# A change to a kernel

A Trainium2 kernel in Tile for eight cores. Each change is traced through the code before it is run; then its result is given, and at the end why.

## The inputs

From the reference program:

~~~python
kernel_name = 'mk_flamingo_gated_d1_seqx_r4_92af99'
~~~

The reference program's inputs, by name, type and shape, before any split over the cores:

~~~text
x: bfloat16 [4, 512, 512]
ctx_2048: bfloat16 [4, 512, 512]
g_xattn: bfloat16 [1]
g_ffn: bfloat16 [1]
L0_xattn_Wq: bfloat16 [512, 512]
L0_xattn_bq: bfloat16 [512]
L0_xattn_Wk: bfloat16 [512, 512]
L0_xattn_bk: bfloat16 [512]
L0_xattn_Wv: bfloat16 [512, 512]
L0_xattn_bv: bfloat16 [512]
L0_xattn_Wo: bfloat16 [512, 512]
L0_xattn_bo: bfloat16 [512]
L0_ffn_weight: bfloat16 [512, 512]
L0_ffn_scale_weight: bfloat16 [512]
L0_ffn_bias: bfloat16 [512]
~~~

## The kernel

This version passes the check below.

~~~python
import concourse.bass as bass
import concourse.tile as tile
from concourse import mybir
from concourse.replica_groups import get_cc_xor_peer_info
BF = mybir.dt.bfloat16
F32 = mybir.dt.float32
ALU = mybir.AluOpType
ACTF = mybir.ActivationFunctionType
AX = mybir.AxisListType
GROUP = [list(range(8))]
ALL8 = ("core_a", "core_b", "hbm")
ORDER = (
    "warm:p warm:p t_k:p warm:p warm:p tc0:p tc1:p warm:p e_k:v bv1:p g_k:g t_q:p cT0b:v t_v:p bv0:p bq1:p st0:v "
    "cT0a:a bq0:p e_q:a wos:g bk0:p e_v:a cT1a:v ag0:v ln0:a cT1b:a g_q:g g_v:g rs0:a masks:g st1:v ag1:v t_o:p "
    "g1:g g2:a wf6:v xn0:v bk1:p ln1:a g3:a e_o:v mk0:p rs1:a wfag:v kn0a:v tx0:p g4:a mk1:p kn0b:a xT0b:v xn1:v "
    "xT0a:a mq0:p kn1b:a tx1:p mask0:p kT1b:v mv0:p kT0a:v qn0b:a kT0b:v kn1a:v qn0a:v xT1b:a kT1a:v qT0a:v "
    "qT0b:v xT1a:a sc0:p vn0b:v mx0:v mq1:p vn0a:a em0:p qn1a:a vT0a:v vT0b:v qn1b:a pr0a:a vP0:v qT1b:v qT1a:v "
    "nm1:g mv1:p pr0b:a nm0:g mask1:p g_o:g vn1a:a sc1:p tg:g pT0a:v pT0b:v vn1b:v sm0a:p sm0b:p wfmm:p vT1a:v "
    "scf:g ls0b:a mx1:v pv0:p wfc:a vT1b:v em1:p ls0a:a sk1a:p rc0b:a pr1a:a sk0a:p vP1:v gsel:g mu0b:v wfn:g "
    "sk1b:p pT1a:v pr1b:a pT1b:v sk0b:p wfs:g bo0a:p rc0a:a t_f:p mu0a:v bo0b:p an0:v e_f:a bo1a:p sm1a:p sm1b:p "
    "ls1a:a ls1b:a bo1b:p pv1:p rc1a:a rc1b:a ta0:p aT0a:v mu1a:v aT0b:a mo0a:p mu1b:v g_f:g an1:v mo0b:p s20a:v "
    "rb0a:a ta1:p tr0a:p rb0b:a aT1b:a s20b:v rT0a:a aT1a:v bf0a:p a20:v tr0b:p l20:a rf0a:a rT0b:v mo1a:p mf0a:p "
    "r20:a mo1b:p bf0b:p s21a:v rb1a:a y0a:v s21b:v rb1b:a rf0b:v mf0b:p tr1a:p tr1b:p bf1b:p rT1b:a bf1a:p y0b:v "
    "rT1a:v a21:v l21:a rf1b:v rf1a:v r21:a mf1a:p y1a:v mf1b:p y1b:v "
).split()
BANKS = (
    "mps ps_k psv1 r1a",
    "psc0 psq0 r0b",
    "ps_f psa1 psc1 psk1 pv1",
    "f0b ps_q psk0 r0a s0 sm0",
    "f1b ps_o ps_v psx0 psx1 r1b",
    "f1a psa0 psr0a psr1b psv0 pv0",
    "f0a psq1 psr0b psr1a s1 sm1",
    "warm",
)
def input_shard_spec():
    return {
        "x": (("core_a", "core_b"), "hbm", None),
        "ctx_2048": (("core_a", "core_b"), "hbm", None),
        "L0_xattn_Wq": (ALL8, None),
        "L0_xattn_Wk": (ALL8, None),
        "L0_xattn_Wv": (ALL8, None),
        "L0_xattn_Wo": (ALL8, None),
        "L0_ffn_weight": (ALL8, None),
        "L0_ffn_scale_weight": (ALL8,),
    }
def kernel(tc, ins, outs):
    nc = tc.nc
    ET = mybir.EngineType
    out = outs[0]
    with (
        tc.sbuf_pool(name="const", bufs=1) as cst,
        tc.psum_pool(name="psum", bufs=1) as pps,
    ):
        x_flat = ins["x"][:, :, :].flatten_outer_dims().rearrange("(t p) d -> p t d", p=128)
        c_flat = ins["ctx_2048"][:, :, :].flatten_outer_dims().rearrange("(t p) d -> p t d", p=128)
        ctx = cst.tile([128, 2, 512], BF, name="ctx")
        xs = cst.tile([128, 2, 512], BF, name="xs")
        wkeys = {"k": "L0_xattn_Wk", "q": "L0_xattn_Wq", "v": "L0_xattn_Wv", "o": "L0_xattn_Wo", "f": "L0_ffn_weight"}
        wn = {k: cst.tile([128, 256], BF, name="wn_" + k) for k in wkeys}
        gg = cst.tile([128, 2], BF, name="gg")
        scr = cst.tile([128, 1], BF, name="scr")
        bias = {k: cst.tile([128, 512], BF, name="bias_" + k) for k in "kqv"}
        bias2 = cst.tile([128, 512], BF, name="bias2")
        wT = {k: cst.tile([128, 8, 256], BF, name="wT_" + k) for k in wkeys}
        PIECES = ("0a", "0b", "1a", "1b")
        recv = {x: cst.tile([128, 8, 256], BF, name="recv" + x) for x in PIECES}
        shared = [wT[k][:] for k in wkeys] + [recv[x][:] for x in PIECES]
        with tc.collective(replica_groups=GROUP, shared_outs=shared, sems=13) as cc, tc.manual_schedule():
            def load_w(k):
                nc.sync.dma_start(out=wn[k][:], in_=ins[wkeys[k]][:, :].rearrange("o (h f) -> h o f", h=2))
            load_w("k")
            nc.sync.dma_start(out=ctx[:], in_=c_flat)
            nc.sync.dma_start(out=xs[:], in_=x_flat)
            for k in "qvof":
                load_w(k)
            nc.sync.dma_start(out=scr[:], in_=ins["L0_ffn_scale_weight"][:].unsqueeze(0).unsqueeze(2)
                              .broadcast_to([2, 64, 1]))
            zero = cst.tile([128, 512], BF, name="zero")
            ident = cst.tile([128, 128], BF, name="ident")
            mL = cst.tile([128, 4, 2, 16], BF, name="mL")
            mR = cst.tile([128, 16, 2, 16], BF, name="mR")
            epsv = cst.tile([128, 1], F32, name="epsv")
            onev = cst.tile([128, 1], F32, name="onev")
            negid = cst.tile([128, 128], BF, name="negid")
            blk1 = cst.tile([128, 128], BF, name="blk1")
            halves = cst.tile([128, 128], F32, name="halves")
            nc.vector.memset(zero[:], 0.0)
            nc.vector.memset(ident[:], 0.0)
            for b in bias.values():
                nc.vector.memset(b[:], 0.0)
            nc.vector.memset(mL[:], 0.0)
            nc.vector.memset(mR[:], 0.0)
            nc.vector.memset(bias2[:], 0.0)
            nc.vector.memset(epsv[:], 1e-5)
            nc.vector.memset(onev[:], 1.0)
            nc.vector.memset(blk1[:], 0.0)
            for r in range(4):
                nc.vector.memset(blk1[32 * r:32 * r + 32, 32 * r:32 * r + 32], 1.0)
            nc.gpsimd.affine_select(out=ident[:], in_=ident[:], compare_op=ALU.not_equal, fill=1.0,
                                    base=0, pattern=[[-1, 128]], channel_multiplier=1)
            for k in "kqv":
                nc.gpsimd.dma_start(out=bias[k][0:1, :], in_=ins["L0_xattn_b" + k][:].unsqueeze(0))
            for i, k in enumerate(("L0_xattn_bo", "L0_ffn_bias")):
                nc.sync.dma_start(out=bias2[i:i + 1, :], in_=ins[k][:].unsqueeze(0))
            for i, k in enumerate(("g_xattn", "g_ffn")):
                nc.sync.dma_start(out=gg[:, i:i + 1], in_=ins[k][:].unsqueeze(0).broadcast_to([128, 1]))
            nc.vector.tensor_scalar(negid[:], ident[:], -1.0, None, op0=ALU.mult)
            for h in range(2):
                nc.vector.tensor_add(halves[:, 64 * h:64 * h + 64], ident[:, 0:64], ident[:, 64:128])
            nc.vector.tensor_scalar(halves[:], halves[:], 0.5, None, op0=ALU.mult)
            nc.scalar.preload_act_table_set("natural_log_exp_and_others")
            bank_of = {n: b for b, names in enumerate(BANKS) for n in names.split()}
            ps, sb = {}, {}
            def psum(name, dtype=F32):
                if name not in ps:
                    ps[name] = pps.tile([128, 2048 // (4 if dtype is F32 else 2)], dtype, name="ps_" + name,
                                        offset=2048 * bank_of[name])
                return ps[name][:]
            def trans(name):
                return psum(name, BF)[:, 0:512]
            def T(name, shape=None, dtype=BF):
                if name not in sb:
                    sb[name] = cst.tile(shape, dtype, name="t_" + name)
                return sb[name]
            def copy(e, o, i, scale=None):
                if e == "a":
                    if scale is None:
                        nc.scalar.copy(o, i)
                    else:
                        nc.scalar.activation(o, i, ACTF.Copy, scale=scale)
                elif scale is None:
                    nc.vector.tensor_copy(o, i)
                else:
                    nc.vector.tensor_scalar(o, i, scale, None, op0=ALU.mult)
            def mm(o, lhsT, rhs, start=False, stop=False):
                nc.tensor.matmul(o, lhsT, rhs, start=start, stop=stop, skip_group_check=True)
            def half(h):
                return slice(256 * (h == "b"), 256 * (h == "b") + 256)
            mv = [cst.tile([128, 2], F32, name="mean_var%d" % t) for t in range(2)]
            rs = [cst.tile([128, 1], F32, name="rstd%d" % t) for t in range(2)]
            gm = cst.tile([128, 2], F32, name="gm")
            tg = cst.tile([128, 2], F32, name="tg")
            gsel = cst.tile([128, 2], BF, name="gsel")
            scf = cst.tile([128, 1], F32, name="scf")
            wst = cst.tile([128, 6], F32, name="wst")
            wmv = cst.tile([128, 2], F32, name="wmv")
            wmean = cst.tile([128, 1], F32, name="wmean")
            wshift = cst.tile([128, 1], F32, name="wshift")
            wos = cst.tile([128, 256], BF, name="wos")
            wfs = cst.tile([128, 256], BF, name="wfs")
            def wap(k, c):
                return wT[k][:].rearrange("p r (c o) -> p r c o", c=4)[:, :, (c % 2) * 2 + c // 2, :]
            def w_trans(k, e):
                src = wfs if k == "f" else wos if k == "o" else wn[k]
                o = psum("ps_" + k, BF)[:, 0:256]
                for c in range(2):
                    nc.tensor.transpose(o[:, c * 128:(c + 1) * 128], src[:, c * 128:(c + 1) * 128], ident[:])
            def w_copy(k, e):
                ws, i = T("ws_" + k, [128, 256]), psum("ps_" + k, BF)[:, 0:256]
                if k in "kqv":
                    copy(e, ws[:].rearrange("p (c d e) -> p c d e", c=4, e=2),
                         i.rearrange("p (c e d) -> p c d e", c=4, e=2))
                else:
                    copy(e, ws[:], i)
            def w_send(k, e):
                sem = cc.sems["kqvof".index(k)]
                n = cc.remote_dma_broadcast_einops(wT[k][:], T("ws_" + k)[:], remote_sem=sem, repeat="R p f -> S p R f")
                cc.wait_inc(sem, n, acquire=[wT[k][:]])
            def step_wos(e):
                (nc.gpsimd if e == "g" else nc.vector).tensor_copy(
                    wos[:].rearrange("p (a d e) -> p a d e", d=32, e=2),
                    wn["o"][:].rearrange("p (a e d) -> p a d e", d=32, e=2))
            def step_masks(e):
                nc.gpsimd.affine_select(out=mL[:], in_=mL[:], compare_op=ALU.not_equal, fill=1.0,
                                        base=0, pattern=[[0, 4], [-1, 2], [0, 16]], channel_multiplier=1)
                nc.gpsimd.affine_select(out=mR[:], in_=mR[:], compare_op=ALU.not_equal, fill=-1e30,
                                        base=-1, pattern=[[0, 16], [1, 2], [0, 16]], channel_multiplier=1)
            def step_warm(e):
                mm(psum("warm"), ident[:], zero[:], True, True)
            def step_g1(e):
                nc.gpsimd.tensor_scalar(gm[:], gg[:], 20.0, -20.0, op0=ALU.min, op1=ALU.max)
            def step_g2(e):
                nc.scalar.activation(gm[:], gm[:], ACTF.Exp, scale=2.0)
            def step_g3(e):
                nc.scalar.activation(gm[:], gm[:], ACTF.Ln, bias=onev[:])
            def step_g4(e):
                nc.scalar.activation(gm[:], gm[:], ACTF.Exp, scale=-1.0)
            def step_tg(e):
                nc.gpsimd.tensor_scalar(tg[:], gm[:], -2.0, 1.0, op0=ALU.mult, op1=ALU.add)
            def step_gsel(e):
                nc.gpsimd.tensor_mul(gsel[:], ident[:, 0:2], tg[:])
            def step_wf6(e):
                nc.vector.bn_stats(wst[:], wn["f"][:])
            def step_wfag(e):
                nc.vector.bn_aggr(wmv[:], wst[:])
            def step_wfmm(e):
                mm(psum("mps")[:, 0:1], halves[:], wmv[:, 0:1], True, True)
            def step_wfc(e):
                copy(e, wmean[:], psum("mps")[:, 0:1])
            def step_scf(e):
                nc.gpsimd.tensor_mul(scf[:], scr[:], tg[:, 1:2])
            def step_wfn(e):
                nc.gpsimd.tensor_scalar(wshift[:], wmean[:], scf[:], -1.0, op0=ALU.mult, op1=ALU.mult)
            def step_wfs(e):
                nc.gpsimd.tensor_scalar(wfs[:], wn["f"][:], scf[:], wshift[:], op0=ALU.mult, op1=ALU.add)
            def transposes(dst, src, cs):
                for c in cs:
                    nc.tensor.transpose(dst[:, c * 128:(c + 1) * 128], src[:, c * 128:(c + 1) * 128], ident[:])
            def step_tc(e, t):
                transposes(trans("psc%d" % t), ctx[:, t, :], range(4))
            def step_cT(e, t, h):
                copy(e, T("cT%d" % t, [128, 512])[:, half(h)], trans("psc%d" % t)[:, half(h)])
            def step_st(e, t):
                nc.vector.bn_stats(T("st%d" % t, [128, 6], F32)[:], xs[:, t, :])
            def step_ag(e, t):
                nc.vector.bn_aggr(mv[t][:], T("st%d" % t)[:])
            def step_ln(e, t):
                nc.scalar.activation(T("lv%d" % t, [128, 1], F32)[:], mv[t][:, 1:2], ACTF.Ln, bias=epsv[:])
            def step_rs(e, t):
                nc.scalar.activation(rs[t][:], T("lv%d" % t)[:], ACTF.Exp, scale=-0.5)
            def step_xn(e, t):
                nc.vector.tensor_scalar(T("xn%d" % t, [128, 512])[:], xs[:, t, :], mv[t][:, 0:1], rs[t][:],
                                        op0=ALU.subtract, op1=ALU.mult)
            def step_tx(e, t):
                transposes(trans("psx%d" % t), T("xn%d" % t), range(4))
            def step_xT(e, t, h):
                copy(e, T("xT%d" % t, [128, 512])[:, half(h)], trans("psx%d" % t)[:, half(h)])
            def proj_bias(k, e, t):
                mm(psum("ps%s%d" % (k, t)), ident[:, 0:1].broadcast_to([128, 128]),
                   bias[k][:].rearrange("p (a e d) -> p a d e", e=2, d=32), True)
            def proj(k, e, t):
                actT = T("%sT%d" % ("x" if k == "q" else "c", t))
                for c in range(4):
                    mm(psum("ps%s%d" % (k, t)), actT[:, c * 128:(c + 1) * 128], wap(k, c), False, c == 3)
            def proj_copy(k, e, t, h):
                copy(e, T("%sn%d" % (k, t), [128, 512])[:, half(h)], psum("ps%s%d" % (k, t))[:, half(h)])
            def to_heads(k, e, t, h):
                a = slice(4 * (h == "b"), 4 * (h == "b") + 4)
                o = T("%sh%d" % (k, t), [128, 512])
                nc.vector.transpose(o[:].bitcast(F32).rearrange("p (t a) -> p a t", a=8)[:, a, :],
                                    T("%sn%d" % (k, t))[:].bitcast(F32).rearrange("p (a d) -> p a d", d=32)[:, a, :])
            def step_vP(e, t):
                nc.vector.transpose(T("vP%d" % t, [128, 16, 32])[:],
                                    T("vh%d" % t)[:].rearrange("p (a t) -> p a t", t=32))
            def quads(body):
                for p in range(16):
                    for r in range(4):
                        body(p, slice(32 * r, 32 * r + 32))
            def step_mask(e, t):
                mm(psum("s%d" % t), mL[:].rearrange("p r t h -> p (r t h)"), mR[:].rearrange("p a t g -> p (a t g)"), True)
            def step_sc(e, t):
                s, q, k = psum("s%d" % t), T("qh%d" % t), T("kh%d" % t)
                quads(lambda p, rr: mm(s[rr, 32 * p:32 * p + 32], q[rr, 32 * p:32 * p + 32], k[rr, 32 * p:32 * p + 32],
                                       False, True))
            def step_mx(e, t):
                nc.vector.tensor_reduce(T("mx%d" % t, [128, 16])[:], psum("s%d" % t).rearrange("p (a c) -> p a c", c=32),
                                        axis=AX.X, op=ALU.max)
            def step_em(e, t):
                mm(psum("s%d" % t), negid[:], T("mx%d" % t)[:].unsqueeze(2).broadcast_to([128, 16, 32]), False, True)
            def step_pr(e, t, h):
                nc.scalar.activation(T("pr%d" % t, [128, 512])[:, half(h)].rearrange("p (a c e) -> p a e c", a=4, e=2),
                                     psum("s%d" % t)[:, half(h)].rearrange("p (a e c) -> p a e c", a=4, e=2), ACTF.Exp)
            def step_pT(e, t, h):
                nc.vector.transpose(T("pT%d" % t, [128, 512])[:, half(h)].bitcast(F32),
                                    T("pr%d" % t)[:, half(h)].bitcast(F32))
            def step_sm(e, t, h):
                mm(psum("sm%d" % t)[:, half(h)], blk1[:], T("pT%d" % t)[:, half(h)], True, True)
            def step_ls(e, t, h):
                nc.scalar.activation(T("ls%d" % t, [128, 512], F32)[:, half(h)], psum("sm%d" % t)[:, half(h)], ACTF.Ln)
            def step_rc(e, t, h):
                nc.scalar.activation(T("rc%d" % t, [128, 512], F32)[:, half(h)].rearrange("p (a e c) -> p a c e", a=4, e=2),
                                     T("ls%d" % t)[:, half(h)].rearrange("p (a c e) -> p a c e", a=4, e=2),
                                     ACTF.Exp, scale=-1.0)
            def step_pv(e, t):
                pv, v, p8 = psum("pv%d" % t), T("vP%d" % t), T("pT%d" % t)[:].rearrange("p (a c e) -> p a c e", a=8, e=2)
                quads(lambda p, rr: mm(pv[rr, 32 * p:32 * p + 32], v[rr, p, :], p8[rr, p // 2, :, p % 2], True, True))
            def step_mu(e, t, h):
                o = T("o%d" % t, [128, 8, 32, 2])
                ts = slice(16 * (h == "b"), 16 * (h == "b") + 16)
                nc.vector.tensor_mul(o[:, :, ts, :].rearrange("p a t e -> p t a e"),
                                     psum("pv%d" % t)[:, half(h)].rearrange("p (t a e) -> p t a e", a=8, e=2),
                                     T("rc%d" % t)[:, half(h)].rearrange("p (t a e) -> p t a e", a=8, e=2))
            def step_an(e, t):
                nc.vector.transpose(T("an%d" % t, [128, 512])[:].bitcast(F32),
                                    T("o%d" % t)[:].rearrange("p a t e -> p (a t e)").bitcast(F32))
            def step_ta(e, t):
                transposes(trans("psa%d" % t), T("an%d" % t), range(4))
            def step_aT(e, t, h):
                copy(e, T("aT%d" % t, [128, 512])[:, half(h)], trans("psa%d" % t)[:, half(h)], tg[:, 0:1])
            def step_nm(e, t):
                nc.gpsimd.tensor_scalar(T("nm%d" % t, [128, 1], F32)[:], mv[t][:, 0:1], -1.0, 1.0, op0=ALU.mult, op1=ALU.mult)
            def res(t, h):
                return psum("r%d%s" % (t, h))[:, 0:256]
            def step_sk(e, t, h):
                mm(res(t, h), ident[:], xs[:, t, half(h)], True)
            def step_bo(e, t, h):
                mm(res(t, h), gsel[:, 0:1].broadcast_to([128, 128]), bias2[:, half(h)])
            def step_mo(e, t, h):
                r = slice(4 * (h == "b"), 4 * (h == "b") + 4)
                for c in range(4):
                    mm(res(t, h), T("aT%d" % t)[:, c * 128:(c + 1) * 128], wap("o", c)[:, r, :], False, c == 3)
            def step_rb(e, t, h):
                o = T("rb%d" % t, [128, 512])[:, half(h)]
                if e == "a":
                    nc.scalar.activation(o, res(t, h), ACTF.Identity, bias=T("nm%d" % t)[:])
                else:
                    nc.vector.tensor_scalar(o, res(t, h), mv[t][:, 0:1], None, op0=ALU.subtract)
            def step_s2(e, t, h):
                nc.vector.bn_stats(T("s2%d" % t, [128, 2, 6], F32)[:, int(h == "b"), :], res(t, h))
            def step_a2(e, t):
                nc.vector.bn_aggr(T("mv2%d" % t, [128, 2], F32)[:], T("s2%d" % t)[:])
            def step_l2(e, t):
                nc.scalar.activation(T("lv2%d" % t, [128, 1], F32)[:], T("mv2%d" % t)[:, 1:2], ACTF.Ln, bias=epsv[:])
            def step_r2(e, t):
                nc.scalar.activation(T("rs2%d" % t, [128, 1], F32)[:], T("lv2%d" % t)[:], ACTF.Exp, scale=-0.5)
            def step_bf(e, t, h):
                mm(res(t, h), gsel[:, 1:2].broadcast_to([128, 128]), bias2[:, half(h)], False, True)
            def step_rf(e, t, h):
                copy(e, T("rf%d" % t, [128, 512], F32)[:, half(h)], res(t, h))
            def step_tr(e, t, h):
                o = trans("psr%d%s" % (t, h))
                transposes(o, T("rb%d" % t), (2, 3) if h == "b" else (0, 1))
            def step_rT(e, t, h):
                copy(e, T("rT%d" % t, [128, 512])[:, half(h)], trans("psr%d%s" % (t, h))[:, half(h)])
            def step_mf(e, t, h):
                r = slice(4 * (h == "b"), 4 * (h == "b") + 4)
                for c in range(4):
                    mm(psum("f%d%s" % (t, h))[:, 0:256], T("rT%d" % t)[:, c * 128:(c + 1) * 128], wap("f", c)[:, r, :],
                       c == 0, c == 3)
            def step_y(e, t, h):
                nc.vector.scalar_tensor_tensor(out=recv["%d%s" % (t, h)][:, 0, :], in0=psum("f%d%s" % (t, h))[:, 0:256],
                                               scalar=T("rs2%d" % t)[:], in1=T("rf%d" % t)[:, half(h)],
                                               op0=ALU.mult, op1=ALU.add)
            steps = dict((n[5:], f) for n, f in locals().items() if n.startswith("step_"))
            kinds = {"t_": w_trans, "e_": w_copy, "g_": w_send}
            finished = []
            for item in ORDER:
                n, e = item.split(":")
                if n[:2] in kinds:
                    kinds[n[:2]](n[2], e)
                elif n in steps:
                    steps[n](e)
                else:
                    h = n[-1] if n[-1] in "ab" else ""
                    n = n[:-1] if h else n
                    kind, t = n[:-1], int(n[-1])
                    args = (t, h) if h else (t,)
                    if kind in steps:
                        steps[kind](e, *args)
                    else:
                        {"b": proj_bias, "m": proj, "n": proj_copy, "T": to_heads}[
                            kind[0] if kind[0] in "bm" else kind[1]](kind[1] if kind[0] in "bm" else kind[0], e, *args)
                    if kind == "y":
                        finished.append("%d%s" % (t, h))
            ov = out[:, :, :].flatten_outer_dims().rearrange("(r t p) f -> t p r f", r=8, t=2)
            for i, x in enumerate(finished):
                buf, near, far = recv[x], cc.sems[5 + 2 * i], cc.sems[6 + 2 * i]
                for arm in tc.SwitchCoreId([ET.Pool, ET.SP]):
                    rank = arm.logical % 8
                    if rank:
                        peer = get_cc_xor_peer_info(arm.logical, rank, node_id_4=arm.node_id_4)
                        cc.remote_dma(buf[:, rank, :], buf[:, 0, :], remote_sem=near if rank < 4 else far,
                                      pid=peer.peer_pid, routing_id=peer.peer_routing_id,
                                      dma_engine_mask=peer.peer_dma_mask)
                    else:
                        for sem, lo, hi in ((near, 1, 4), (far, 4, 8)):
                            total = 0
                            for r in range(lo, hi):
                                peer = get_cc_xor_peer_info(arm.logical + r, r, node_id_4=arm.node_id_4)
                                total += bin(peer.peer_dma_mask).count("1")
                            cc.wait_inc(sem, total, acquire=[buf[:, lo:hi, :]])
                        for lo, hi in ((0, 4), (4, 8)):
                            nc.sync.dma_start(out=ov[int(x[0])][:, lo:hi, half(x[1])], in_=buf[:, lo:hi, :])
~~~

## The check

Each version is built for the chip and then run in the instruction-level simulator with its race detector on. The run must end, and the outputs must be finite and agree with the reference within bounds. A version can fail by a data race, a semaphore race, a deadlock, NaN or inf, wrong values, a read of memory that it has not written, or a refusal by the build. The simulator fills memory that was never written with NaN and refuses most reads of bytes that still belong to an earlier tile. Tile gives a tile its slot at its first write; tiles of one tag take their slots in the order in which the code first writes them, while other ready work may be reordered; a deadlock over slots is found when the kernel is built. The race detector takes semaphore waits and drains, with what follows from them, as order. Queue order serves between TensorE's matmuls and transposes, except in the row-tile case below; on another engine it does not order a compute instruction's write after an earlier compute instruction's read, whatever the distance. It also counts as data races, when nothing orders them, two engines on one PSUM bank and 32-partition quadrant, reads included; two matmuls from different row tiles of one tiling mode into one bank and quadrant; and two Pool instructions in which different Q7 cores both read or both write the same 16 partitions, the cores being counted from each operand's start partition. A wait on an engine's compute instruction covers its earlier compute instructions. Most reads of SBUF or PSUM bytes last written under another tensor's name are refused, padding included.

## Change 1, to the kernel above

~~~diff
--- before.py
+++ after.py
@@ -10,28 +10,30 @@
 GROUP = [list(range(8))]
 ALL8 = ("core_a", "core_b", "hbm")
 ORDER = (
-    "warm:p warm:p t_k:p warm:p warm:p tc0:p tc1:p warm:p e_k:v bv1:p g_k:g t_q:p cT0b:v t_v:p bv0:p bq1:p st0:v "
-    "cT0a:a bq0:p e_q:a wos:g bk0:p e_v:a cT1a:v ag0:v ln0:a cT1b:a g_q:g g_v:g rs0:a masks:g st1:v ag1:v t_o:p "
-    "g1:g g2:a wf6:v xn0:v bk1:p ln1:a g3:a e_o:v mk0:p rs1:a wfag:v kn0a:v tx0:p g4:a mk1:p kn0b:a xT0b:v xn1:v "
-    "xT0a:a mq0:p kn1b:a tx1:p mask0:p kT1b:v mv0:p kT0a:v qn0b:a kT0b:v kn1a:v qn0a:v xT1b:a kT1a:v qT0a:v "
-    "qT0b:v xT1a:a sc0:p vn0b:v mx0:v mq1:p vn0a:a em0:p qn1a:a vT0a:v vT0b:v qn1b:a pr0a:a vP0:v qT1b:v qT1a:v "
-    "nm1:g mv1:p pr0b:a nm0:g mask1:p g_o:g vn1a:a sc1:p tg:g pT0a:v pT0b:v vn1b:v sm0a:p sm0b:p wfmm:p vT1a:v "
-    "scf:g ls0b:a mx1:v pv0:p wfc:a vT1b:v em1:p ls0a:a sk1a:p rc0b:a pr1a:a sk0a:p vP1:v gsel:g mu0b:v wfn:g "
-    "sk1b:p pT1a:v pr1b:a pT1b:v sk0b:p wfs:g bo0a:p rc0a:a t_f:p mu0a:v bo0b:p an0:v e_f:a bo1a:p sm1a:p sm1b:p "
-    "ls1a:a ls1b:a bo1b:p pv1:p rc1a:a rc1b:a ta0:p aT0a:v mu1a:v aT0b:a mo0a:p mu1b:v g_f:g an1:v mo0b:p s20a:v "
-    "rb0a:a ta1:p tr0a:p rb0b:a aT1b:a s20b:v rT0a:a aT1a:v bf0a:p a20:v tr0b:p l20:a rf0a:a rT0b:v mo1a:p mf0a:p "
-    "r20:a mo1b:p bf0b:p s21a:v rb1a:a y0a:v s21b:v rb1b:a rf0b:v mf0b:p tr1a:p tr1b:p bf1b:p rT1b:a bf1a:p y0b:v "
-    "rT1a:v a21:v l21:a rf1b:v rf1a:v r21:a mf1a:p y1a:v mf1b:p y1b:v "
+    "warm:p warm:p t_k:p warm:p warm:p tc0a:p e_k:v cT0a:v g_k:g tc1a:p tc0b:p st0:v cT1a:a tc1b:p warm:p cT1b:a "
+    "ag0:v t_q:p masks:g wf6:v t_v:p mask0a:p e_q:a ln0:a mask1a:p cT0b:v wos:g Bv:p t_o:p wfag:v e_v:a Bk:p Bq:p "
+    "g_q:g nm0:g wfmm:p rs0:a mask0b:p Bev:a wfc:a e_o:v mask1b:p xn0:v g_v:g tx0b:p st1:v Bek:a g_o:g xT0b:a "
+    "mk0b:p ag1:v kn0b:v mk1b:p ln1:a mz:g kT0b:v nm1:g rs1:a mk0a:p tx0a:p Beq:a kn1b:v kT1b:v nmr1:g kn0a:v "
+    "g1:g g2:a kT0a:v xn1:g mk1a:p tx1b:p xT0a:a g3:a kn1a:v tx1a:p mq0b:p kT1a:v g4:a xT1b:a qn0b:v qT0b:v "
+    "xT1a:a mq0a:p qn0a:v qT0a:v tg:g mq1b:p mq1a:p qn1b:v qn1a:v sc0b:p sc0a:p mx0b:v mx0a:v mv0b:p em0b:p "
+    "bv1b:p scf:g em0a:p mv0a:p qT1b:v qT1a:v vn0b:v pr0b:a pT0b:v sc1a:p wfn:g vT0b:v vn0a:v pr0a:a sm0b:p "
+    "sc1b:p pT0a:v mv1b:p mx1a:v sm0a:p mx1b:v vT0a:v em1a:p em1b:p vP0b:v mv1a:p ls0b:a pv0b:p rc0b:a vP0a:v "
+    "vn1b:a wfs:g tb0:g tb1:g u0:g u1:g vT1b:v pr1a:a pr1b:a pT1b:v bv1a:p pT1a:v ls0a:a pv0a:p mu0b:v t_f:p "
+    "rc0a:a mu0a:v sm1b:p sm1a:p vn1a:a vT1a:v an0a:v an0b:v e_f:a ls1b:a ta0a:p ta0b:p ls1a:a rc1b:a vP1b:v "
+    "g_f:g vP1a:v pv1b:p pv1a:p rc1a:a aT0b:v aT0a:a w0:g w1:g mu1b:v mo0b:p mo0a:p mu1a:v an1b:v rf0a:a an1a:v "
+    "ta1a:p rb0b:v rb0a:v ta1b:p tr0b:p tr0a:p aT1b:v aT1a:a rT0b:a mo1b:p s20a:v s20b:v rT0a:a a20:v mf0b:p "
+    "rf0b:v l20:a rp0a:g rb1b:v r20:a mo1a:p y0b:v rf1b:a rb1a:v mf0a:p s21b:v tr1b:p y0a:v tr1a:p rf1a:a rp1b:g "
+    "rT1b:a s21a:v rT1a:a mf1b:p mf1a:p a21:v l21:a r21:a rp1a:g y1b:v y1a:v "
 ).split()
 BANKS = (
-    "mps ps_k psv1 r1a",
-    "psc0 psq0 r0b",
-    "ps_f psa1 psc1 psk1 pv1",
-    "f0b ps_q psk0 r0a s0 sm0",
-    "f1b ps_o ps_v psx0 psx1 r1b",
-    "f1a psa0 psr0a psr1b psv0 pv0",
-    "f0a psq1 psr0b psr1a s1 sm1",
-    "warm",
+    "mps ps_k ps_v psc1a psk0b psq1b psr0b psv0b psv1a psx0a psx1a r1a",
+    "ps_o ps_q psa1a psc0a pv0a pv1a s1b",
+    "psc0b s0b",
+    "f0b psBv psc1b psk0a psq0b psq1a psr0a psr1b psv1b psx0b pv1b r0a sm1a",
+    "pv0b s0a sm0b",
+    "f0a f1a psa0a r0b s1a sm1b warm",
+    "psBk psk1b psx1b",
+    "f1b psBq ps_f psa0b psa1b psk1a psq0a psr1a psv0a r1b sm0a",
 )
 def input_shard_spec():
     return {
@@ -60,8 +62,8 @@
         wn = {k: cst.tile([128, 256], BF, name="wn_" + k) for k in wkeys}
         gg = cst.tile([128, 2], BF, name="gg")
         scr = cst.tile([128, 1], BF, name="scr")
-        bias = {k: cst.tile([128, 512], BF, name="bias_" + k) for k in "kqv"}
-        bias2 = cst.tile([128, 512], BF, name="bias2")
+        rows = cst.tile([128, 512], BF, name="rows")
+        bof = cst.tile([128, 2, 512], BF, name="bof")
         wT = {k: cst.tile([128, 8, 256], BF, name="wT_" + k) for k in wkeys}
         PIECES = ("0a", "0b", "1a", "1b")
         recv = {x: cst.tile([128, 8, 256], BF, name="recv" + x) for x in PIECES}
@@ -72,10 +74,8 @@
             load_w("k")
             nc.sync.dma_start(out=ctx[:], in_=c_flat)
             nc.sync.dma_start(out=xs[:], in_=x_flat)
-            for k in "qvof":
-                load_w(k)
-            nc.sync.dma_start(out=scr[:], in_=ins["L0_ffn_scale_weight"][:].unsqueeze(0).unsqueeze(2)
-                              .broadcast_to([2, 64, 1]))
+            load_w("q")
+            load_w("v")
             zero = cst.tile([128, 512], BF, name="zero")
             ident = cst.tile([128, 128], BF, name="ident")
             mL = cst.tile([128, 4, 2, 16], BF, name="mL")
@@ -85,13 +85,17 @@
             negid = cst.tile([128, 128], BF, name="negid")
             blk1 = cst.tile([128, 128], BF, name="blk1")
             halves = cst.tile([128, 128], F32, name="halves")
+            nc.vector.memset(ident[:], 0.0)
+            nc.vector.memset(rows[:], 0.0)
+            for i, k in enumerate("kqv"):
+                nc.sync.dma_start(out=rows[i:i + 1, :], in_=ins["L0_xattn_b" + k][:].unsqueeze(0))
+            load_w("o")
+            load_w("f")
+            nc.sync.dma_start(out=scr[:], in_=ins["L0_ffn_scale_weight"][:].unsqueeze(0).unsqueeze(2)
+                              .broadcast_to([2, 64, 1]))
             nc.vector.memset(zero[:], 0.0)
-            nc.vector.memset(ident[:], 0.0)
-            for b in bias.values():
-                nc.vector.memset(b[:], 0.0)
             nc.vector.memset(mL[:], 0.0)
             nc.vector.memset(mR[:], 0.0)
-            nc.vector.memset(bias2[:], 0.0)
             nc.vector.memset(epsv[:], 1e-5)
             nc.vector.memset(onev[:], 1.0)
             nc.vector.memset(blk1[:], 0.0)
@@ -99,10 +103,6 @@
                 nc.vector.memset(blk1[32 * r:32 * r + 32, 32 * r:32 * r + 32], 1.0)
             nc.gpsimd.affine_select(out=ident[:], in_=ident[:], compare_op=ALU.not_equal, fill=1.0,
                                     base=0, pattern=[[-1, 128]], channel_multiplier=1)
-            for k in "kqv":
-                nc.gpsimd.dma_start(out=bias[k][0:1, :], in_=ins["L0_xattn_b" + k][:].unsqueeze(0))
-            for i, k in enumerate(("L0_xattn_bo", "L0_ffn_bias")):
-                nc.sync.dma_start(out=bias2[i:i + 1, :], in_=ins[k][:].unsqueeze(0))
             for i, k in enumerate(("g_xattn", "g_ffn")):
                 nc.sync.dma_start(out=gg[:, i:i + 1], in_=ins[k][:].unsqueeze(0).broadcast_to([128, 1]))
             nc.vector.tensor_scalar(negid[:], ident[:], -1.0, None, op0=ALU.mult)
@@ -141,7 +141,6 @@
             rs = [cst.tile([128, 1], F32, name="rstd%d" % t) for t in range(2)]
             gm = cst.tile([128, 2], F32, name="gm")
             tg = cst.tile([128, 2], F32, name="tg")
-            gsel = cst.tile([128, 2], BF, name="gsel")
             scf = cst.tile([128, 1], F32, name="scf")
             wst = cst.tile([128, 6], F32, name="wst")
             wmv = cst.tile([128, 2], F32, name="wmv")
@@ -188,8 +187,17 @@
                 nc.scalar.activation(gm[:], gm[:], ACTF.Exp, scale=-1.0)
             def step_tg(e):
                 nc.gpsimd.tensor_scalar(tg[:], gm[:], -2.0, 1.0, op0=ALU.mult, op1=ALU.add)
-            def step_gsel(e):
-                nc.gpsimd.tensor_mul(gsel[:], ident[:, 0:2], tg[:])
+            def step_mz(e):
+                for i, k in enumerate(("L0_xattn_bo", "L0_ffn_bias")):
+                    nc.gpsimd.memset(bof[:, i, 0:1], 0.0)
+                    nc.sync.dma_start(out=bof[:, i, :], in_=ins[k][:].unsqueeze(0).broadcast_to([128, 512]))
+            def heads_cols(ap):
+                return ap.rearrange("p (a e d) -> p a d e", e=2, d=32)
+            def step_B(e, k):
+                mm(psum("psB" + k), ident[:, "kqv".index(k):"kqv".index(k) + 1].broadcast_to([128, 128]),
+                   heads_cols(rows[:]), True, True)
+            def step_Be(e, k):
+                copy(e, T("bias_" + k, [128, 512], F32)[:], psum("psB" + k))
             def step_wf6(e):
                 nc.vector.bn_stats(wst[:], wn["f"][:])
             def step_wfag(e):
@@ -207,10 +215,12 @@
             def transposes(dst, src, cs):
                 for c in cs:
                     nc.tensor.transpose(dst[:, c * 128:(c + 1) * 128], src[:, c * 128:(c + 1) * 128], ident[:])
-            def step_tc(e, t):
-                transposes(trans("psc%d" % t), ctx[:, t, :], range(4))
+            def chunks(h):
+                return (2, 3) if h == "b" else (0, 1)
+            def step_tc(e, t, h):
+                transposes(trans("psc%d%s" % (t, h)), ctx[:, t, :], chunks(h))
             def step_cT(e, t, h):
-                copy(e, T("cT%d" % t, [128, 512])[:, half(h)], trans("psc%d" % t)[:, half(h)])
+                copy(e, T("cT%d" % t, [128, 512])[:, half(h)], trans("psc%d%s" % (t, h))[:, half(h)])
             def step_st(e, t):
                 nc.vector.bn_stats(T("st%d" % t, [128, 6], F32)[:], xs[:, t, :])
             def step_ag(e, t):
@@ -219,108 +229,133 @@
                 nc.scalar.activation(T("lv%d" % t, [128, 1], F32)[:], mv[t][:, 1:2], ACTF.Ln, bias=epsv[:])
             def step_rs(e, t):
                 nc.scalar.activation(rs[t][:], T("lv%d" % t)[:], ACTF.Exp, scale=-0.5)
+            def step_nmr(e, t):
+                nc.gpsimd.tensor_scalar(T("nmr%d" % t, [128, 1], F32)[:], mv[t][:, 0:1], rs[t][:], -1.0,
+                                        op0=ALU.mult, op1=ALU.mult)
             def step_xn(e, t):
-                nc.vector.tensor_scalar(T("xn%d" % t, [128, 512])[:], xs[:, t, :], mv[t][:, 0:1], rs[t][:],
-                                        op0=ALU.subtract, op1=ALU.mult)
-            def step_tx(e, t):
-                transposes(trans("psx%d" % t), T("xn%d" % t), range(4))
+                o = T("xn%d" % t, [128, 512])[:]
+                if e == "g":
+                    nc.gpsimd.tensor_scalar(o, xs[:, t, :], rs[t][:], T("nmr%d" % t)[:], op0=ALU.mult, op1=ALU.add)
+                else:
+                    nc.vector.tensor_scalar(o, xs[:, t, :], mv[t][:, 0:1], rs[t][:], op0=ALU.subtract, op1=ALU.mult)
+            def step_tx(e, t, h):
+                transposes(trans("psx%d%s" % (t, h)), T("xn%d" % t), chunks(h))
             def step_xT(e, t, h):
-                copy(e, T("xT%d" % t, [128, 512])[:, half(h)], trans("psx%d" % t)[:, half(h)])
-            def proj_bias(k, e, t):
-                mm(psum("ps%s%d" % (k, t)), ident[:, 0:1].broadcast_to([128, 128]),
-                   bias[k][:].rearrange("p (a e d) -> p a d e", e=2, d=32), True)
-            def proj(k, e, t):
+                copy(e, T("xT%d" % t, [128, 512])[:, half(h)], trans("psx%d%s" % (t, h))[:, half(h)])
+            def proj_bias(k, e, t, h):
+                x = "ps%s%d%s" % (k, t, h)
+                i = "kqv".index(k)
+                mm(psum(x)[:, 0:256], ident[:, i:i + 1].broadcast_to([128, 128]), heads_cols(rows[:, half(h)]), x not in open_)
+                open_.add(x)
+            def proj(k, e, t, h):
+                x = "ps%s%d%s" % (k, t, h)
                 actT = T("%sT%d" % ("x" if k == "q" else "c", t))
+                r = slice(4 * (h == "b"), 4 * (h == "b") + 4)
                 for c in range(4):
-                    mm(psum("ps%s%d" % (k, t)), actT[:, c * 128:(c + 1) * 128], wap(k, c), False, c == 3)
+                    mm(psum(x)[:, 0:256], actT[:, c * 128:(c + 1) * 128], wap(k, c)[:, r, :], c == 0 and x not in open_)
+                open_.add(x)
+            open_ = set()
             def proj_copy(k, e, t, h):
-                copy(e, T("%sn%d" % (k, t), [128, 512])[:, half(h)], psum("ps%s%d" % (k, t))[:, half(h)])
+                o, i = T("%sn%d" % (k, t), [128, 512])[:, half(h)], psum("ps%s%d%s" % (k, t, h))[:, 0:256]
+                if e == "a":
+                    nc.scalar.copy(o, i)
+                else:
+                    nc.vector.tensor_add(o, i, T("bias_" + k)[:, half(h)])
             def to_heads(k, e, t, h):
                 a = slice(4 * (h == "b"), 4 * (h == "b") + 4)
                 o = T("%sh%d" % (k, t), [128, 512])
                 nc.vector.transpose(o[:].bitcast(F32).rearrange("p (t a) -> p a t", a=8)[:, a, :],
                                     T("%sn%d" % (k, t))[:].bitcast(F32).rearrange("p (a d) -> p a d", d=32)[:, a, :])
-            def step_vP(e, t):
-                nc.vector.transpose(T("vP%d" % t, [128, 16, 32])[:],
-                                    T("vh%d" % t)[:].rearrange("p (a t) -> p a t", t=32))
-            def quads(body):
-                for p in range(16):
+            def step_vP(e, t, h):
+                ps_ = slice(8 * (h == "b"), 8 * (h == "b") + 8)
+                nc.vector.transpose(T("vP%d" % t, [128, 16, 32])[:, ps_, :],
+                                    T("vh%d" % t)[:, half(h)].rearrange("p (a t) -> p a t", t=32))
+            def quads(h, body):
+                for p in range(8):
                     for r in range(4):
-                        body(p, slice(32 * r, 32 * r + 32))
-            def step_mask(e, t):
-                mm(psum("s%d" % t), mL[:].rearrange("p r t h -> p (r t h)"), mR[:].rearrange("p a t g -> p (a t g)"), True)
-            def step_sc(e, t):
-                s, q, k = psum("s%d" % t), T("qh%d" % t), T("kh%d" % t)
-                quads(lambda p, rr: mm(s[rr, 32 * p:32 * p + 32], q[rr, 32 * p:32 * p + 32], k[rr, 32 * p:32 * p + 32],
-                                       False, True))
-            def step_mx(e, t):
-                nc.vector.tensor_reduce(T("mx%d" % t, [128, 16])[:], psum("s%d" % t).rearrange("p (a c) -> p a c", c=32),
+                        body(8 * (h == "b") + p, slice(32 * p, 32 * p + 32), slice(32 * r, 32 * r + 32))
+            def step_mask(e, t, h):
+                mm(psum("s%d%s" % (t, h))[:, 0:256], mL[:].rearrange("p r t h -> p (r t h)"),
+                   mR[:, 0:8].rearrange("p a t g -> p (a t g)"), True)
+            def step_sc(e, t, h):
+                s, q, k = psum("s%d%s" % (t, h)), T("qh%d" % t), T("kh%d" % t)
+                quads(h, lambda p, cc_, rr: mm(s[rr, cc_], q[rr, 32 * p:32 * p + 32], k[rr, 32 * p:32 * p + 32], False, True))
+            def step_mx(e, t, h):
+                nc.vector.tensor_reduce(T("mx%d%s" % (t, h), [128, 8])[:],
+                                        psum("s%d%s" % (t, h))[:, 0:256].rearrange("p (a c) -> p a c", c=32),
                                         axis=AX.X, op=ALU.max)
-            def step_em(e, t):
-                mm(psum("s%d" % t), negid[:], T("mx%d" % t)[:].unsqueeze(2).broadcast_to([128, 16, 32]), False, True)
+            def step_em(e, t, h):
+                mm(psum("s%d%s" % (t, h))[:, 0:256], negid[:], T("mx%d%s" % (t, h))[:].unsqueeze(2).broadcast_to([128, 8, 32]),
+                   False, True)
             def step_pr(e, t, h):
                 nc.scalar.activation(T("pr%d" % t, [128, 512])[:, half(h)].rearrange("p (a c e) -> p a e c", a=4, e=2),
-                                     psum("s%d" % t)[:, half(h)].rearrange("p (a e c) -> p a e c", a=4, e=2), ACTF.Exp)
+                                     psum("s%d%s" % (t, h))[:, 0:256].rearrange("p (a e c) -> p a e c", a=4, e=2), ACTF.Exp)
             def step_pT(e, t, h):
                 nc.vector.transpose(T("pT%d" % t, [128, 512])[:, half(h)].bitcast(F32),
                                     T("pr%d" % t)[:, half(h)].bitcast(F32))
             def step_sm(e, t, h):
-                mm(psum("sm%d" % t)[:, half(h)], blk1[:], T("pT%d" % t)[:, half(h)], True, True)
+                mm(psum("sm%d%s" % (t, h))[:, 0:256], blk1[:], T("pT%d" % t)[:, half(h)], True, True)
             def step_ls(e, t, h):
-                nc.scalar.activation(T("ls%d" % t, [128, 512], F32)[:, half(h)], psum("sm%d" % t)[:, half(h)], ACTF.Ln)
+                nc.scalar.activation(T("ls%d" % t, [128, 512], F32)[:, half(h)], psum("sm%d%s" % (t, h))[:, 0:256], ACTF.Ln)
             def step_rc(e, t, h):
                 nc.scalar.activation(T("rc%d" % t, [128, 512], F32)[:, half(h)].rearrange("p (a e c) -> p a c e", a=4, e=2),
                                      T("ls%d" % t)[:, half(h)].rearrange("p (a c e) -> p a c e", a=4, e=2),
                                      ACTF.Exp, scale=-1.0)
-            def step_pv(e, t):
-                pv, v, p8 = psum("pv%d" % t), T("vP%d" % t), T("pT%d" % t)[:].rearrange("p (a c e) -> p a c e", a=8, e=2)
-                quads(lambda p, rr: mm(pv[rr, 32 * p:32 * p + 32], v[rr, p, :], p8[rr, p // 2, :, p % 2], True, True))
+            def step_pv(e, t, h):
+                pv, v = psum("pv%d%s" % (t, h)), T("vP%d" % t)
+                p8 = T("pT%d" % t)[:].rearrange("p (a c e) -> p a c e", a=8, e=2)
+                quads(h, lambda p, cc_, rr: mm(pv[rr, cc_], v[rr, p, :], p8[rr, p // 2, :, p % 2], True, True))
             def step_mu(e, t, h):
                 o = T("o%d" % t, [128, 8, 32, 2])
                 ts = slice(16 * (h == "b"), 16 * (h == "b") + 16)
                 nc.vector.tensor_mul(o[:, :, ts, :].rearrange("p a t e -> p t a e"),
-                                     psum("pv%d" % t)[:, half(h)].rearrange("p (t a e) -> p t a e", a=8, e=2),
+                                     psum("pv%d%s" % (t, h))[:, 0:256].rearrange("p (t a e) -> p t a e", a=8, e=2),
                                      T("rc%d" % t)[:, half(h)].rearrange("p (t a e) -> p t a e", a=8, e=2))
-            def step_an(e, t):
-                nc.vector.transpose(T("an%d" % t, [128, 512])[:].bitcast(F32),
-                                    T("o%d" % t)[:].rearrange("p a t e -> p (a t e)").bitcast(F32))
-            def step_ta(e, t):
-                transposes(trans("psa%d" % t), T("an%d" % t), range(4))
+            def step_an(e, t, h):
+                nc.vector.transpose(T("an%d" % t, [128, 512])[:, half(h)].bitcast(F32),
+                                    T("o%d" % t)[:].rearrange("p a t e -> p (a t e)")[:, half(h)].bitcast(F32))
+            def step_ta(e, t, h):
+                transposes(trans("psa%d%s" % (t, h)), T("an%d" % t), chunks(h))
             def step_aT(e, t, h):
-                copy(e, T("aT%d" % t, [128, 512])[:, half(h)], trans("psa%d" % t)[:, half(h)], tg[:, 0:1])
+                copy(e, T("aT%d" % t, [128, 512])[:, half(h)], trans("psa%d%s" % (t, h))[:, half(h)], tg[:, 0:1])
             def step_nm(e, t):
                 nc.gpsimd.tensor_scalar(T("nm%d" % t, [128, 1], F32)[:], mv[t][:, 0:1], -1.0, 1.0, op0=ALU.mult, op1=ALU.mult)
             def res(t, h):
                 return psum("r%d%s" % (t, h))[:, 0:256]
-            def step_sk(e, t, h):
-                mm(res(t, h), ident[:], xs[:, t, half(h)], True)
-            def step_bo(e, t, h):
-                mm(res(t, h), gsel[:, 0:1].broadcast_to([128, 128]), bias2[:, half(h)])
+            def step_tb(e, i):
+                nc.gpsimd.tensor_scalar(T("tb%d" % i, [128, 512], F32)[:], bof[:, i, :], tg[:, i:i + 1], 1.0,
+                                        op0=ALU.mult, op1=ALU.mult)
+            def step_u(e, t):
+                nc.gpsimd.tensor_add(T("u%d" % t, [128, 512], F32)[:], xs[:, t, :], T("tb0")[:])
+            def step_w(e, t):
+                nc.gpsimd.tensor_add(T("w%d" % t, [128, 512], F32)[:], T("u%d" % t)[:], T("tb1")[:])
             def step_mo(e, t, h):
                 r = slice(4 * (h == "b"), 4 * (h == "b") + 4)
                 for c in range(4):
-                    mm(res(t, h), T("aT%d" % t)[:, c * 128:(c + 1) * 128], wap("o", c)[:, r, :], False, c == 3)
+                    mm(res(t, h), T("aT%d" % t)[:, c * 128:(c + 1) * 128], wap("o", c)[:, r, :], c == 0, c == 3)
             def step_rb(e, t, h):
-                o = T("rb%d" % t, [128, 512])[:, half(h)]
-                if e == "a":
-                    nc.scalar.activation(o, res(t, h), ACTF.Identity, bias=T("nm%d" % t)[:])
-                else:
-                    nc.vector.tensor_scalar(o, res(t, h), mv[t][:, 0:1], None, op0=ALU.subtract)
+                nc.vector.scalar_tensor_tensor(out=T("rb%d" % t, [128, 512])[:, half(h)], in0=res(t, h), scalar=T("nm%d" % t)[:],
+                                               in1=T("u%d" % t)[:, half(h)], op0=ALU.add, op1=ALU.add)
             def step_s2(e, t, h):
-                nc.vector.bn_stats(T("s2%d" % t, [128, 2, 6], F32)[:, int(h == "b"), :], res(t, h))
+                nc.vector.bn_stats(T("s2%d" % t, [128, 2, 6], F32)[:, int(h == "b"), :], T("rb%d" % t)[:, half(h)])
             def step_a2(e, t):
                 nc.vector.bn_aggr(T("mv2%d" % t, [128, 2], F32)[:], T("s2%d" % t)[:])
             def step_l2(e, t):
                 nc.scalar.activation(T("lv2%d" % t, [128, 1], F32)[:], T("mv2%d" % t)[:, 1:2], ACTF.Ln, bias=epsv[:])
             def step_r2(e, t):
                 nc.scalar.activation(T("rs2%d" % t, [128, 1], F32)[:], T("lv2%d" % t)[:], ACTF.Exp, scale=-0.5)
-            def step_bf(e, t, h):
-                mm(res(t, h), gsel[:, 1:2].broadcast_to([128, 128]), bias2[:, half(h)], False, True)
             def step_rf(e, t, h):
-                copy(e, T("rf%d" % t, [128, 512], F32)[:, half(h)], res(t, h))
+                o, w = T("rf%d" % t, [128, 512], F32)[:, half(h)], T("w%d" % t)[:, half(h)]
+                if e == "a":
+                    nc.scalar.copy(T("rp%d" % t, [128, 512], F32)[:, half(h)], res(t, h))
+                else:
+                    nc.vector.tensor_add(o, res(t, h), w)
+            def step_rp(e, t, h):
+                nc.gpsimd.tensor_add(T("rf%d" % t, [128, 512], F32)[:, half(h)], T("rp%d" % t)[:, half(h)],
+                                     T("w%d" % t)[:, half(h)])
             def step_tr(e, t, h):
                 o = trans("psr%d%s" % (t, h))
-                transposes(o, T("rb%d" % t), (2, 3) if h == "b" else (0, 1))
+                transposes(o, T("rb%d" % t), chunks(h))
             def step_rT(e, t, h):
                 copy(e, T("rT%d" % t, [128, 512])[:, half(h)], trans("psr%d%s" % (t, h))[:, half(h)])
             def step_mf(e, t, h):
@@ -341,6 +376,8 @@
                     kinds[n[:2]](n[2], e)
                 elif n in steps:
                     steps[n](e)
+                elif n[0] == "B":
+                    steps[n[:-1]](e, n[-1])
                 else:
                     h = n[-1] if n[-1] in "ab" else ""
                     n = n[:-1] if h else n
~~~

### Trace

1. The diff, in order.
- `ORDER` and `BANKS`: new sequence; most PSUM tiles split into `a`/`b` halves over eight banks.
- `bias` and `bias2` give way to `rows` [128,512] and `bof` [128,2,512]; `gsel` goes.
- Loads of `o`, `f` and `scr` move after the row loads; the Pool bias DMAs go.
- `step_mz`, `step_B`, `step_Be`, `nmr`, `tb`, `u`, `w` and `rp` are new.
- Transposes, projections, scores, softmax, `pv` and `an` work by halves.
- `rb`, `s2` and `rf` change source; `sk`, `bo` and `bf` go; dispatch gains `n[0] == "B"`.

2. Dispatch. "Bv" is not in `steps`, so `steps["B"](e, "v")` runs; "Bev" gives `steps["Be"](e, "v")`. "tb0" gives kind `tb`, t 0; "nmr1" gives `nmr`; "rp0a" gives `rp`, 0, a. "bv1b" gives `proj_bias("v", "p", 1, "b")`, and "mk0b" gives `proj`. `open_` is assigned before the loop calls anything. Every item reaches a function with the right number of arguments.

3. Bias rows. `nc.vector.memset(rows[:], 0.0)` covers all partitions; the DMAs then fill rows 0, 1 and 2. `ident[:, i:i+1]` broadcast as stationary operand picks row i for every output partition. `heads_cols` yields order (a, d, e), the order in which `w_copy` lays k, q and v weight columns. `Bek` precedes `kn0b`, `Beq` precedes `qn0b`, `Bev` precedes `vn0b`. No bias is read unwritten.

4. Does any projection copy drop its bias? The ScalarE branch is a plain copy. Only `vn1b:a` and `vn1a:a` take it, and `bv1b` and `bv1a` exist for exactly these. `bv1b` comes before `mv1b`: it starts the bank, and `mv1b` finds the name in `open_` and adds. `mv1a` comes before `bv1a`: c == 0 starts, then `bv1a` adds with start False. All other copies use `tensor_add` with one PSUM input and one SBUF input, legal on VectorE.

5. Could another start clear those bits in between? The Trainium skill's PSUM page says `first_mm` clears a whole bank's bits in the written quadrants. Bank 3 between `bv1b` and `vn1b`: its neighbours `psq1a` (ended at `qn1a`) and `sm1a` (begins after `vn1b`) stay outside. Bank 0 between `mv1a` and `vn1a`: `psv0b` ended at `vn0b`, `psr0b` begins later. Both sums survive.

6. Bank lifetimes, all eight.
- 0: ps_k, psc1a, ps_v, mps, psk0b, psx0a, psx1a, psq1b, psv0b, psv1a, psr0b, r1a. Each last reader (`e_k`, `cT1a`, `e_v`, `wfc`, `kn0b`, `xT0a`, `xT1a`, `qn1b`, `vn0b`, `vn1a`, `rT0b`) stands before the next first write.
- 1: psc0a, ps_q, ps_o, s1b, pv0a, pv1a, psa1a. `e_o` precedes `mask1b`; `pr1b` precedes `pv0a`; `mu1a` precedes `ta1a`.
- 2: `cT0b` precedes `mask0b`.
- 3: psc1b, psBv, psx0b, psk0a, psq0b, psq1a, psv1b, sm1a, pv1b, r0a, psr0a, f0b, psr1b. `ls1a` precedes `pv1b`; `mu1b` precedes `mo0a`; `rb0a` precedes `tr0a`; `y0b` precedes `tr1b`.
- 4: s0a, sm0b, pv0b: `pr0a` then `sm0b`, `ls0b` then `pv0b`.
- 5: warm, s1a, sm1b, psa0a, r0b, f0a, f1a: the last warm precedes `mask1a`; `rf0b` precedes `mf0a`; `y0a` precedes `mf1a`.
- 6: psBk, psk1b, psx1b.
- 7: psBq, psk1a, psq0a, psv0a, sm0a, ps_f, psa0b, psa1b, r1b, psr1a, f1b. `ls0a` precedes `t_f`; `rf1b` and `rb1b` precede `tr1a`; `rT1a` precedes `mf1b`.
No two lifetimes interleave, so no cycle over slots and no stale read follows.

7. Halves that are not halves. `to_heads` writes a-groups across every t, so half of `vh` needs both transposes. `vT0b`, `vT0a` precede `vP0b`; `vT1b`, `vT1a` precede `vP1b`. Scores read all of `qh`/`kh` for a t half: `qT0a` and `kT0a` precede `sc0b`, and `qT1a` precedes `sc1a`. `an` half a reads a 0..3 over all 32 t: `mu0b`, `mu0a` precede `an0a`, and `mu1a` precedes `an1b`. The splits hold.

8. `quads`: h = b, p = 0 gives index 8, output columns 0:32, q columns 256:288; p = 7 gives index 15, output 224:256. `r` runs diagonally, so each row tile writes its own quadrant. `pv` reads `p8[rr, 4..7]`, which is `pT` half b. `mR[:, 0:8]` suffices because mR's pattern has step 0 over its 16 groups. `em` covers 256 columns with a broadcast [128,8,32].

9. Residual. `mo` now starts at c == 0. `rb` = res − mean + u, where u = x + bo·tg0; the earlier sum was the same. `s2` reads `rb`, shifted by a per-row constant that leaves the variance unchanged, rounded to bf16. `rf` = res + u + tb1, as before with `bf`. On ScalarE only `rp` is written, and `rp0a`, `rp1b`, `rp1a` complete `rf` before `y0a`, `y1b`, `y1a`. `w0`/`w1` follow `u` and `tb1`.

10. Pool operands: `tb`, `u`, `w`, `rp`, `nmr` and `xn1` touch SBUF only, all starting at partition 0, so each Q7 core keeps its own partitions. `nmr1` follows `rs1` and `ag1`; x·rs − mean·rs equals the other branch. `bof` gets a memset of one column, then the DMA writes the whole row; that overlap is a tracked write after write, and `tb0` follows both. `tg` is written before `scf`, `tb` and `aT`.

11. Are there matmul groups with no stop? `proj` never passes stop True. The PSUM page says `last_mm` has no observable effect, and `skip_group_check=True` is passed.

12. Queues. SP row DMAs wait on a VectorE memset issued at the start; mz DMAs wait on Pool. `g_k` to `g_f` each keep their own semaphore, and `finished` has four entries, sems 5 to 12. Growth is about 22 KiB of fp32 tiles, far from the limit. Shared reads of `r0a` by ScalarE and VectorE are of one tensor, which the bank tracker serializes.

13. Weighing. No fault was found. The riskiest new access is `bv1a` adding into `psv1a` after `mv1a`; `x not in open_` with bank 0's quiet interval closes it. Remaining doubt lies in bf16 statistics and unseen builder checks. The forecast is a pass.

Verdict before the run: it passes the check (chance of passing: 84 in 100).

### Result

The version passed the check.

## Why change 1 passed

A near version was refused by the build:

~~~text
ValueError: I-553: Engine Pool is invalid for TensorScalarPtr instruction. Must be DVE. A scalar_tensor_tensor runs only on the Vector engine (DVE), and the compiler refuses the program. Use nc.vector.scalar_tensor_tensor
~~~

From that version to this one (the hunks that bear on the fault; one other is left out):

~~~diff
--- before.py
+++ after.py
@@ -323,10 +323,11 @@
             def res(t, h):
                 return psum("r%d%s" % (t, h))[:, 0:256]
+            def step_tb(e, i):
+                nc.gpsimd.tensor_scalar(T("tb%d" % i, [128, 512], F32)[:], bof[:, i, :], tg[:, i:i + 1], 1.0,
+                                        op0=ALU.mult, op1=ALU.mult)
             def step_u(e, t):
-                nc.gpsimd.scalar_tensor_tensor(out=T("u%d" % t, [128, 512], F32)[:], in0=bof[:, 0, :], scalar=tg[:, 0:1],
-                                               in1=xs[:, t, :], op0=ALU.mult, op1=ALU.add)
+                nc.gpsimd.tensor_add(T("u%d" % t, [128, 512], F32)[:], xs[:, t, :], T("tb0")[:])
             def step_w(e, t):
-                nc.gpsimd.scalar_tensor_tensor(out=T("w%d" % t, [128, 512], F32)[:], in0=bof[:, 1, :], scalar=tg[:, 1:2],
-                                               in1=T("u%d" % t)[:], op0=ALU.mult, op1=ALU.add)
+                nc.gpsimd.tensor_add(T("w%d" % t, [128, 512], F32)[:], T("u%d" % t)[:], T("tb1")[:])
             def step_mo(e, t, h):
                 r = slice(4 * (h == "b"), 4 * (h == "b") + 4)
~~~

The exposed place is the new residual arithmetic on Pool. `step_u` must form x + bo·tanh(g), a product and a sum of two tensors with a per-partition scalar. Here that is split: `step_tb` does `nc.gpsimd.tensor_scalar(...)` on `bof[:, i, :]` with `tg[:, i:i + 1]`, and `step_u` and `step_w` are plain `nc.gpsimd.tensor_add`.

The near version fused both in `nc.gpsimd.scalar_tensor_tensor(out=T("u%d" % t, ...` and the same in `step_w`. Its message says "Engine Pool is invalid for TensorScalarPtr instruction. Must be DVE". So the deciding rule, that a `scalar_tensor_tensor` runs only on the Vector engine, comes from the message; the GPSIMD page does not state it. The message names no line. Both `nc.gpsimd` uses break the rule, and `u0:g` precedes any `w`, so `step_u` is likely the one met first. The other fused uses, in `step_rb` and `step_y`, are `nc.vector`.

One hunk is not printed; `ORDER` must differ in it, since only this version has `step_tb`, and the message does not concern the order. `tb0:g tb1:g u0:g u1:g` puts each product before its reader. The near version was not run, since no program was built.

On a chip. No chip run of this version is shown, and a pass in the simulator leaves that open.

The trace in hindsight. The forecast was right. Recounted: 22 KiB of fp32 tiles (three bias, two each of `tb`, `u`, `w`, `rp`, at 2048 bytes), semaphores 5 to 12, the `quads` indices 8 and 15, and the bank lifetimes of step 6 agree with the code. Steps 4 to 6 carry the bias sums and the bank reuse.

Step 10 is the one that touches the real risk, but it looks only at memory and start partitions ("touch SBUF only") and does not ask whether Pool may issue each kind of instruction, which is where the near version fell. The pass settles step 13's doubts over bf16 statistics, within the check's bounds, and over unseen builder checks.

To carry over. When elementwise work moves to Pool, check each instruction kind against the engine as well as its operands' memory: a fused `scalar_tensor_tensor` is refused there, while `tensor_scalar` followed by `tensor_add` was accepted in this kernel.
